# A change to a kernel

A Trainium2 kernel in raw Bass. Each change is traced through the code before it is run; then its result is given, and at the end why.

## The inputs

From the reference program:

~~~python
kernel_name = 'mk_sandwich_d1_jaxref_r4_667b44'
~~~

The reference program's inputs, by name, type and shape:

~~~text
L0_attn_x: float32 [2, 2048, 256]
L0_attn_Wq: float32 [1024, 256]
L0_attn_Wk: float32 [1024, 256]
L0_attn_Wv: float32 [1024, 256]
L0_attn_Wa: float32 [1024, 256]
L0_attn_ba: float32 [1024]
L0_attn_Wb: float32 [16, 256]
L0_attn_bb: float32 [16]
L0_attn_Wg: float32 [16, 256]
L0_attn_bg: float32 [16]
L0_attn_WaR: float32 [1024, 256]
L0_attn_baR: float32 [1024]
L0_attn_Wo: float32 [256, 1024]
L0_attn_ln_w: float32 [256]
L0_attn_ln_b: float32 [256]
L0_ffn_router_w: float32 [64, 256]
L0_ffn_e_bias: float32 [64]
L0_ffn_Wg: float32 [64, 256, 128]
L0_ffn_Wu: float32 [64, 256, 128]
L0_ffn_Wd: float32 [64, 128, 256]
L0_ffn_SWg: float32 [256, 256]
L0_ffn_SWu: float32 [256, 256]
L0_ffn_SWd: float32 [256, 256]
~~~

## The kernel

This version passes the check below. Parts that the changes do not touch are left out, as marked.

~~~python
# ... lines 1 to 4 stand in the diff
ALU = mybir.AluOpType
ACT = mybir.ActivationFunctionType
F32 = mybir.dt.float32
AX_X = mybir.AxisListType.X
P = 128
C = 64
NB = 6
NW = 2
# ... lines 13 to 16 left out
E = 64
# ... lines 18 to 21 left out
TILES = 320
TABLE = TILES * P + P
BLOCKS = 32
X_RING = 6
Y_RING = 3
ROW = 256 + 1
TAIL = 5600
PACK = 2 * 257 + 256
# ... lines 30 to 36 left out
def order_of_jobs(n, chunks):
    front, route = n + 1 < chunks, n >= 1
    def two(kind):
        return [(kind, "0"), (kind, "1")]
    def free(kind):
        return [("free", kind + "0"), ("free", kind + "1")]
    ends = [("A", f"{g}{h}") for g, h in STREAMS] * front
    if n < 0:
        return ends + two("V")
# ... lines 46 to 52 stand in the diff
    def __init__(self, chunks):
        self.chunks = chunks
        self.engine, self.emptied, self.done, self.before = {}, {}, {}, {}
        self.place = {}
        for table, banks in ((SMALL, range(NB)), (WIDE, range(NB, NB + NW))):
            seen, user = collections.Counter(), {}
            signalled, ready = 0, collections.deque(banks)
            for n in range(-1, chunks):
                for kind, i in order_of_jobs(n, chunks):
# ... lines 62 to 70 left out
                    self.before[n, name] = user.get(bank)
                    self.emptied[n, name] = seen[table[kind]]
# ... lines 73 to 84 stand in the diff
    stored = sum(blank_before(m + 1) - blank_before(m) for m in range(n % 3, n + 1, 3))
    eng.wait_ge(t.sem[f"blank{n % 3}_stored"], 16 * stored)
def need(eng, t, name, value):
    if value > 0:
        eng.wait_ge(t.sem[name], value)
def wait_done(eng, t, o, n, name):
    eng.wait_ge(t.sem["front_mm" if o.engine[n, name][0] else "mm_done"], o.done[n, name])
def wait_emptied(eng, t, o, n, name):
    front, engine = o.engine[n, name]
    if engine == "out":
        eng.wait_ge(t.sem["out_emptied"], o.emptied[n, name])
    else:
        eng.wait_ge(t.sem["front_" + engine if front else engine + "_emptied"], o.emptied[n, name])
class Tensors:
    pass
def semaphores(nc, ctx, names):
    sems = {n: ctx.enter_context(nc.semaphore(n)) for n in names}
    return sems, [sems[n] for n in names]
def alloc_shared(nc, ctx):
    t = Tensors()
    def sb(name, shape, dtype=F32):
        return ctx.enter_context(nc.sbuf_tensor(name, shape, dtype))
    t.ident = sb("ident", [P, P])
    t.ps = [ctx.enter_context(nc.psum_tensor(f"bank{i}", [P, 512], F32)) for i in range(8)]
    names = ["consts_loaded", "x_loaded", "x_res_loaded",
             "mm_done", "front_mm", "dve_emptied", "act_emptied", "out_emptied", "front_dve", "front_act",
             "dve_link", "act_link", "ln_var_ready", "ln_guess_ready", "xhat_ready", "x2_made", "y_normed", "res_ready",
             "keys_squared", "norm_ready", "bg_exp_ready", "beta_ready", "key_ready",
             "coef_ready", "act_diag", "pool_diag", "restart_ready", "queries_made",
             "N_ready", "T_ready", "inv_s_ready", "inv_r_ready", "B_ready", "BR_ready", "PR_flipped", "PR_done", "O_flipped", "O_begun", "O_done",
             "scan_done", "log_ready", "dec_ready", "plus_made", "states_ready", "pool_link", "xf_ready",
# ... lines 116 to 123 stand in the diff
    t.sem, t.sems = semaphores(nc, ctx, names)
    return t
def alloc_tail(nc, ctx, t):
    def sb(name, shape, dtype=F32):
        return ctx.enter_context(nc.sbuf_tensor(name, shape, dtype))
# ... lines 129 to 132 left out
    take = carve(t.tail, TAIL)
# ... lines 134 to 137 left out
    t.shg, t.shu, t.shd = (take(512).rearrange("p (k n) -> p k n", n=256) for i in range(3))
    t.sh_sig, t.sh_h, t.sh_y = take(2 * P), take(2 * P), take(256)
    t.upper, t.ones_sq = take(P), take(P)
    t.rw = take(2 * E).rearrange("p (k n) -> p k n", n=E)
    (t.sel, t.sel_sum, t.place, t.score, t.sfc, t.work, t.page_at, t.room, t.page_top, t.total, t.rank, t.fresh,
     t.shift, pages0, pages1) = (take(E) for i in range(15))
    t.pages = [pages0, pages1]
    t.place8 = take(TOP)
    t.e_bias, t.top = take(E), take(E).rearrange("p (g n) -> p g n", n=8)
    t.gsum, t.gtop, t.grep, t.gmask = (take(8) for i in range(4))
    t.wsum = take(2)
# ... lines 149 to 159 stand in the diff
    t.bg_bias = sb("bg_bias", [P, 2, 16])
    t.lnw, t.lnb = sb("lnw", [P, 2]), sb("lnb", [P, 2])
    t.eye = sb("eye", [P, C])
# ... lines 163 to 182 stand in the diff
    t.pq = sb("pq", [P, 2, 16, C])
    t.rqplus = sb("rqplus", [P, 16, C])
    t.V, t.KRt = sb("V", [P, 16, C]), sb("KRt", [P, 16, C])
    t.bgz = sb("bgz", [P, 2, 16])
    t.beta = [sb(f"beta{i}", [P, 2, 16]) for i in range(2)]
    t.L = [sb("L_s", [P, 16, C]), sb("L_r", [P, 16, C])]
    t.T, t.N, t.Z = (sb(n, [P, 32, Q]) for n in ("T", "N", "Z"))
    t.D = t.T
    t.tri, t.step = sb("tri", [P, Q, Q]), sb("step", [P, 256])
    t.inv = [sb("inv_s", [P, 16, C]), sb("inv_r", [P, 16, C])]
    t.pqT = sb("pqT", [P, 16, 2, C])
    t.rqT = sb("rqT", [P, 16, C])
    t.kT = [sb("kT_s", [P, 16, C]), sb("kT_r", [P, 16, C])]
    t.B, t.U = sb("B", [P, 16, C]), sb("U", [P, 16, C])
    t.BR = sb("BR", [P, 16, C])
def alloc_weights(nc, ctx, t):
    t.more = ctx.enter_context(nc.sbuf_tensor("more", [P, 544], F32))
    t.tile_expert = ctx.enter_context(nc.sbuf_tensor("tile_expert", [1, 3 * P], I32))
    t.w = ctx.enter_context(nc.sbuf_tensor("w", [P, E, PACK], F32))
def alloc_experts(t):
    take = carve(t.tail, TAIL)
    t.x_slot = [take(ROW) for i in range(X_RING)]
    t.y_slot = [take(256) for i in range(Y_RING)]
    t.xT_slot, t.h_slot, t.hT_slot, t.sig_slot = ([take(n) for i in range(3)] for n in (2 * P, P, P, P + 1))
    t.term = [take(256) for i in range(4)]
    t.x2_row = take(256)
    take = carve(t.more, 544)
    t.total_row = [take(256) for i in range(2)]
    t.share, t.fin_stats, t.fin_mv, t.fin_tmp = take(8), take(6), take(2), take(2)
# ... lines 212 to 253 left out
    link(nc.vector.match_replace(out=t.grep[:], in_to_replace=t.gtop[:], in_values=t.gsum[:], imm_value=-BIG))
# ... lines 255 to 257 left out
def route_best(nc, t, link):
    link(nc.vector.max(t.gtop[:], t.sfc[:]))
    link(nc.vector.match_replace(out=t.work[:], in_to_replace=t.gtop[:], in_values=t.sfc[:], imm_value=-BIG))
    link(nc.vector.tensor_scalar(t.sel[:], t.work[:], -BIG, None, ALU.is_equal))
    nc.vector.tensor_tensor(t.sel_sum[:], t.sel_sum[:], t.sel[:], ALU.add).then_inc(t.sem["sel_ready"], 1)
def route_weights(nc, t, link, row):
    link(nc.vector.tensor_tensor(t.work[:], t.sel[:], t.score[:], ALU.mult))
# ... lines 265 to 274 stand in the diff
    link(nc.vector.scalar_tensor_tensor(out=t.shift[:], in0=after[:], scalar=float(P), in1=t.page_top[:],
                                        op0=ALU.mult, op1=ALU.subtract))
    nc.vector.tensor_tensor(t.rank[:], t.rank[:], t.page_at[:], ALU.add)
    link(nc.vector.tensor_tensor(t.place[:], t.place[:], t.shift[:], ALU.mult))
    nc.vector.tensor_tensor(t.shift[:], t.shift[:], t.fresh[:], ALU.mult)
    link(nc.vector.tensor_tensor(t.place[:], t.place[:], t.rank[:], ALU.add))
    nc.vector.scalar_tensor_tensor(out=t.room[:], in0=t.fresh[:], scalar=float(P), in1=t.room[:],
                                   op0=ALU.mult, op1=ALU.add)
    link(nc.vector.scalar_tensor_tensor(out=t.place[:], in0=t.place[:], scalar=1.0, in1=t.sel[:],
                                        op0=ALU.add, op1=ALU.mult))
    link(nc.vector.tensor_tensor(t.page_at[:], t.page_at[:], t.shift[:], ALU.add))
    nc.vector.scalar_tensor_tensor(out=t.page_top[:], in0=t.page_at[:], scalar=float(P), in1=t.room[:],
                                   op0=ALU.add, op1=ALU.add)
# ... lines 288 to 297 left out
def wait_scattered(eng, t, count, which=range(TOP)):
# ... lines 299 to 316 left out
        mm = nc.tensor.matmul(ps[:, 0:256], t.sh_h[:, P * half:P * half + P], t.shd[:, half, :],
                              start=(half == 0), stop=(half == 1))
    return mm
def rank_matmuls(nc, t, ps):
    nc.tensor.matmul(ps[:, 0:E], t.upper[:, :], t.sel[:], start=True, stop=True)
    return nc.tensor.matmul(ps[:, E:2 * E], t.ones_sq[:, :], t.sel_sum[:], start=True, stop=True)
# ... lines 323 to 341 left out
        mm = nc.tensor.matmul(ps[:, 256 * m:256 * m + 256], t.ones_pair[:, :],
                              squares[:, 512 * i + 256 * m:512 * i + 256 * m + 256], start=True, stop=True)
    return mm
def key_norms(nc, t, link, sums):
    link(nc.scalar.activation(sums, sums, ACT.Ln, bias=t.tiny[:, 1:2]))
# ... lines 347 to 366 left out
def attention(nc, t, chunks, X, d):
    o = Order(chunks)
    with nc.Block() as block:
# ... lines 370 to 373 left out
        def _(sp):
            def blank_pages(n, begin, end):
                for i in range(begin, end):
                    sp.dma_start(d.table[P * i + 1:P * i + P + 1, :], t.blank[:, :]).then_inc(
                        t.sem[f"blank{n % 3}_stored"], 16)
            for n in range(chunks):
                front, route, ahead = flags(n)
                first = blank_before(n)
                blank_pages(n, first, (3 * first + blank_before(n + 1)) // 4)
                if ahead:
# ... lines 384 to 389 stand in the diff
                    sp.dma_start(t.x_res[C * b:C * b + C, :], X(n, b)).then_inc(t.sem["x_res_loaded"], 16)
                blank_pages(n, (3 * first + blank_before(n + 1)) // 4, (first + blank_before(n + 1)) // 2)
                sp.wait_ge(t.sem["N_ready"], n + 1)
                blank_pages(n, (first + blank_before(n + 1)) // 2, blank_before(n + 1))
                sp.wait_ge(t.sem["sh_ready"], n + 1)
                sp.dma_start(d.sh(n), t.sh_y[:, :]).then_inc(t.sem["sh_stored"], 16)
            sp.wait_ge(t.sem["x_loaded"], 32 * (chunks - 2))
            for n in range(chunks - 3, chunks):
# ... lines 398 to 403 stand in the diff
            def begin(n, name):
                if o.before[n, name]:
                    wait_emptied(pe, t, o, *o.before[n, name])
                return o.bank(t, n, name)
            def four(banks, unit, pairs, first=True, last=True, whole=False, rows=range(8), flip=0):
                for i in rows:
                    for m, (lhsT, rhs) in enumerate(pairs):
                        begin, end = m == 0, m == len(pairs) - 1
                        if whole:
                            begin, end = first and i == rows[0] and begin, last and i == rows[-1] and end
# ... lines 414 to 438 left out
                mm.then_inc(t.sem["front_mm"], 1)
# ... lines 440 to 457 left out
            for n in range(chunks):
                front, route, ahead = flags(n)
# ... lines 460 to 464 left out
                    mm.then_inc(t.sem["front_mm"], 1)
# ... lines 466 to 477 left out
                    gate_matmuls(nc, t, ps).then_inc(t.sem["front_mm"], 1)
# ... lines 479 to 497 left out
                mm.then_inc(t.sem["front_mm"], 1)
# ... lines 499 to 503 left out
                mm.then_inc(t.sem["front_mm"], 1)
# ... lines 505 to 512 left out
                        norm_matmul(nc, t, ps, i).then_inc(t.sem["front_mm"], 1)
                ps = begin(n, "SG")
                shared_up(nc, t, ps).then_inc(t.sem["front_mm"], 1)
                O, PR = both(n, "O"), both(n, "PR")
# ... lines 517 to 523 left out
                four(PR, mixed, keys, first=False, last=False, whole=True, rows=(0, 2, 4, 6))[1].then_inc(t.sem["O_begun"], 1)
                def second_product(g):
                    wait_emptied(pe, t, o, n, f"Z{g}")
                    ps = begin(n, f"X{g}")
                    for u in range(16):
                        for j in range(2):
                            top = slice(C * j, C * j + Q)
                            mm = nc.tensor.matmul(ps[top, Q * u:Q * u + Q], t.T[top, 16 * g + u, :],
                                                  t.Z[top, 16 * g + u, :], start=True, stop=True)
                    mm.then_inc(t.sem["mm_done"], 1)
# ... lines 534 to 543 left out
                second_product(0)
                pe.wait_ge(t.sem["B_ready"], n + 1)
# ... lines 546 to 555 stand in the diff
                wait_emptied(pe, t, o, n, "SG")
                shared_down(nc, t, ps).then_inc(t.sem["front_mm"], 1)
                wait_emptied(pe, t, o, n, "X1")
# ... lines 559 to 572 stand in the diff
                for hp in range(8):
                    rows = t.V[:, at_out(hp):at_out(hp) + 2, :].rearrange("p b n -> p (b n)")
                    mm = nc.tensor.matmul(ps[:, 0:256], rows, t.wo[:, hp, :], start=(hp == 0), stop=(hp == 7))
                mm.then_inc(t.sem["mm_done"], 1)
                if front:
# ... lines 578 to 580 left out
        def _(dve):
            links = [0]
            def link(ins):
                links[0] += 1
                ins.then_inc(t.sem["dve_link"], 1)
                dve.wait_ge(t.sem["dve_link"], links[0])
            def mm(n, name):
                wait_done(dve, t, o, n, name)
                return o.bank(t, n, name)
# ... lines 590 to 592 left out
            def masked(n):
                dve.wait_ge(t.sem["coef_ready"], o.base("coef_ready", n + 1))
# ... lines 595 to 597 left out
                                            ALU.mult).then_inc(t.sem["dve_emptied"], 1)
# ... lines 599 to 603 left out
            for n in range(chunks):
                front, route, ahead = flags(n)
# ... lines 606 to 624 left out
                                            ALU.subtract).then_inc(t.sem["dve_emptied"], 1)
# ... lines 626 to 637 left out
                                            ALU.mult).then_inc(t.sem["dve_emptied"], 1)
# ... lines 639 to 642 left out
                                            ALU.mult).then_inc(t.sem["dve_emptied"], 1)
# ... lines 644 to 660 left out
                    dve.wait_ge(t.sem["PR_done"], 2 * n + h + 1)
                    ps = o.bank(t, n, f"PR{h}")
                    nc.vector.tensor_tensor(r, by_mixed(t.V, h), in_pairs(ps),
                                            ALU.subtract).then_inc(t.sem["dve_emptied"], 1)
# ... lines 665 to 669 left out
                if route:
                    dve.wait_ge(t.sem["sel_ready"], o.base("sel_ready", n + 1))
                    route_weights(nc, t, link, t.xrow[n % 2])
                dve.wait_ge(t.sem["O_begun"], n + 1)
                for h in range(2):
                    ps = mm(n, f"SU{h}")
                    nc.vector.tensor_tensor(by_pair(t.S, h), in_pairs(ps), by_pair(t.S, h),
                                            ALU.add).then_inc(t.sem["dve_emptied"], 1)
                if front:
# ... lines 679 to 681 left out
                    dve.wait_ge(t.sem["dec_ready"], 2 * n + 2)
# ... lines 683 to 687 left out
                for h in range(2):
                    ps = mm(n, f"RU{h}")
                    nc.vector.tensor_tensor(by_pair(t.R, h), in_pairs(ps), by_pair(t.R, h),
                                            ALU.add).then_inc(t.sem["dve_emptied"], 1)
                ps = mm(n, "OUT")
                dve.wait_ge(t.sem["x2_stored"], 16 * n + 16)
                nc.vector.tensor_tensor(t.y[:], ps[:, 0:256], t.res[n % 3][:], ALU.add).then_inc(t.sem["dve_emptied"], 1)
# ... lines 695 to 707 stand in the diff
                    route_record(nc, t, link, n)
                    count_pages(nc, t, n, link)
                wait_emptied(dve, t, o, n, "OUT")
        @block.scalar
        def _(act):
            links = [0]
            def link(ins):
                links[0] += 1
                ins.then_inc(t.sem["act_link"], 1)
                act.wait_ge(t.sem["act_link"], links[0])
            def mm(n, name):
                wait_done(act, t, o, n, name)
                return o.bank(t, n, name)
            def empty(n, name, dst):
                ps = mm(n, name)
                nc.scalar.copy(dst, blk(ps[:, :])).then_inc(t.sem["act_emptied"], 1)
            def front_copy(n, name, dst):
                ps = mm(n, name)
                nc.scalar.copy(dst, blk(ps[:, :])).then_inc(t.sem["front_act"], 1)
# ... lines 727 to 740 left out
            def exp_gate(n, gate):
                for i in range(2):
                    ps = mm(n, f"{'ar'[gate]}{i}")
                    for m in range(4):
                        hp = 4 * i + m
                        ins = nc.scalar.activation(t.z[:, gate, P * hp:P * hp + P], ps[:, P * m:P * m + P], ACT.Exp,
                                                   bias=t.neg_bias[:, gate, hp:hp + 1], scale=-1.0)
                    ins.then_inc(t.sem["front_act"], 1)
# ... lines 749 to 754 left out
                nc.scalar.activation(t.c[:, gate, :, :], t.c[:, gate, :, :], ACT.Exp).then_inc(t.sem["dec_ready"], 1)
# ... lines 756 to 758 left out
            def decay_state(n, g, state):
                for h in range(2):
                    wait_emptied(act, t, o, n, f"{'SR'[g]}U{h}")
# ... lines 762 to 775 left out
            for n in range(chunks):
                front, route, ahead = flags(n)
                norms = o.base("ln_var_ready", n)
                need(act, t, "queries_made", o.base("queries_made", n))
                if front:
                    exp_gate(n, 0)
# ... lines 782 to 792 stand in the diff
                    nc.scalar.activation(t.beta[(n + 1) % 2][:], t.bgz[:], ACT.Exp, scale=-1.0).then_inc(t.sem["beta_ready"], 1)
                    log_gate(n, 0)
                if front:
# ... lines 796 to 798 left out
                    need(act, t, "plus_made", o.base("plus_made", n))
                    nc.scalar.activation(t.norms[:], t.k[:].rearrange("p u n -> p (u n)"),
                                         ACT.Square).then_inc(t.sem["keys_squared"], 1)
                ps = mm(n, "RT")
                nc.scalar.copy(t.xfs[:], ps[:, 0:2 * P].rearrange("p (k n) -> p k n", n=P)).then_inc(t.sem["front_act"], 1)
                if ahead:
                    layer_norm(1, norms + 4, t.xhat[:, :], t.res[(n + 2) % 3][:, :]).then_inc(t.sem["xhat_ready"], 1)
# ... lines 806 to 808 left out
                nc.scalar.activation(t.score[:], ps[:, 0:E], ACT.Exp, scale=-1.0).then_inc(t.sem["front_act"], 1)
# ... lines 810 to 812 left out
                if front:
                    front_copy(n, "q0", t.q[:, half[0], :])
                    front_copy(n, "q1", t.q[:, half[1], :])
                    for i in range(2):
                        ps = mm(n, f"NS{i}")
                        nc.scalar.activation(t.norms[:, 512 * i:512 * i + 512], ps[:, :], ACT.Relu,
                                             bias=t.tiny[:, 0:1]).then_inc(t.sem["front_act"], 1)
                    wait_emptied(act, t, o, n, "NS1")
                    key_norms(nc, t, link, t.norms[:])
                if n >= 1:
                    wait_emptied(act, t, o, n - 1, "SG")
                shared_hidden_on_scalar(nc, act, t, link, mm(n, "SG"))
                act.wait_ge(t.sem["N_ready"], n + 1)
# ... lines 826 to 853 stand in the diff
                nc.scalar.copy(t.sh_y[:], ps[:, 0:256]).then_inc(t.sem["front_act"], 1)
                wait_emptied(act, t, o, n, "SD")
                act.sem_inc(t.sem["sh_ready"], 1)
                for h in range(2):
                    empty(n, f"W{h}", t.B[:, half[h], :])
                for h in range(2):
                    act.wait_ge(t.sem["O_done"], 2 * n + h + 1)
                    nc.scalar.copy(t.V[:, half[h], :], blk(o.bank(t, n, f"O{h}")[:, :])).then_inc(t.sem["out_emptied"], 1)
# ... lines 862 to 871 left out
        def _(pool):
# ... lines 873 to 881 left out
            for n in range(chunks):
                front, route, ahead = flags(n)
# ... lines 884 to 916 left out
def first_front(nc, t, X, d, consts, late):
    with nc.Block() as block:
# ... lines 919 to 963 left out
                pool.wait_ge(t.sem["dec_ready"], g + 1)
# ... lines 965 to 974 left out
            def link(ins):
                links[0] += 1
                ins.then_inc(t.sem["dve_link"], 1)
                dve.wait_ge(t.sem["dve_link"], links[0])
# ... lines 979 to 982 left out
                    dve.wait_ge(t.sem["front_mm"], 1)
# ... lines 984 to 997 left out
                    dve.wait_ge(t.sem["front_mm"], 1 + 2 * gate + i + 1)
# ... lines 999 to 1001 left out
                        bc(t.gate_bias[:, gate, 4 * i:4 * i + 4], P), ALU.add).then_inc(t.sem["front_dve"], 1)
# ... lines 1003 to 1007 left out
            dve.wait_ge(t.sem["front_mm"], 10)
# ... lines 1009 to 1014 left out
            dve.wait_ge(t.sem["dec_ready"], 2)
# ... lines 1016 to 1022 left out
            mm.then_inc(t.sem["front_mm"], 1)
# ... lines 1024 to 1031 left out
                    mm.then_inc(t.sem["front_mm"], 1)
# ... lines 1033 to 1038 left out
                mm.then_inc(t.sem["front_mm"], 1)
            pe.wait_ge(t.sem["late_loaded"], 16 * len(late))
            pe.wait_ge(t.sem["front_dve"], 4)
            gate_matmuls(nc, t, t.ps[2]).then_inc(t.sem["front_mm"], 1)
            pe.wait_ge(t.sem["keys_squared"], 1)
            for i in range(2):
                norm_matmul(nc, t, t.ps[i], i).then_inc(t.sem["front_mm"], 1)
        @block.scalar
        def _(act):
            links = [0]
            def link(ins):
                links[0] += 1
                ins.then_inc(t.sem["act_link"], 1)
                act.wait_ge(t.sem["act_link"], links[0])
# ... lines 1053 to 1062 left out
            act.wait_ge(t.sem["front_mm"], 1)
# ... lines 1064 to 1069 left out
                act.wait_ge(t.sem["front_dve"], 2 * gate + 2)
                link(nc.scalar.activation(t.z[:, gate, :], t.z[:, gate, :], ACT.Exp, scale=-1.0))
                nc.scalar.activation(t.z[:, gate, :], t.z[:, gate, :], ACT.Ln, bias=1.0).then_inc(t.sem["log_ready"], 1)
            for h in range(2):
                act.wait_ge(t.sem["front_mm"], 5 + h + 1)
                ins = nc.scalar.copy(t.k[:, half[h], :], blk(t.ps[4 + h][:, :]))
            ins.then_inc(t.sem["front_act"], 1)
            for h in range(2):
                act.wait_ge(t.sem["front_mm"], 7 + h + 1)
                ins = nc.scalar.copy(t.q[:, half[h], :], blk(t.ps[6 + h][:, :]))
            ins.then_inc(t.sem["front_act"], 1)
            for gate in range(2):
                act.wait_ge(t.sem["scan_done"], gate + 1)
                link(nc.scalar.activation(t.dec[:, gate, :, :], t.c[:, gate, :, :], ACT.Exp, scale=-1.0))
                nc.scalar.activation(t.c[:, gate, :, :], t.c[:, gate, :, :], ACT.Exp).then_inc(t.sem["dec_ready"], 1)
            act.wait_ge(t.sem["front_mm"], 10)
# ... lines 1086 to 1088 left out
            for i in range(2):
                act.wait_ge(t.sem["front_mm"], 11 + i)
# ... lines 1091 to 1093 left out
def last_tile(nc, t, d, chunks):
    before, row = t.xrow[(chunks - 1) % 2], t.xrow[chunks % 2]
# ... lines 1096 to 1103 stand in the diff
            def link(ins):
                links[0] += 1
                ins.then_inc(t.sem["dve_link"], 1)
                dve.wait_ge(t.sem["dve_link"], links[0])
# ... lines 1108 to 1114 left out
            nc.vector.tensor_tensor(t.y[:], t.x_res[:], t.y[:], ALU.add).then_inc(t.sem["x2_made"], 1)
# ... lines 1116 to 1120 left out
            route_best(nc, t, link)
            dve.wait_ge(t.sem["sel_ready"], 1)
# ... lines 1123 to 1129 stand in the diff
            link(nc.vector.tensor_copy(t.order_i[:], t.page_order[:]))
            nc.vector.tensor_scalar(t.tab_i[:], t.order_i[:], E - 1, None, ALU.bitwise_and).then_inc(t.sem["tab_ready"], 1)
# ... lines 1132 to 1134 left out
        def _(act):
            links = [0]
            def link(ins):
                links[0] += 1
                ins.then_inc(t.sem["act_link"], 1)
                act.wait_ge(t.sem["act_link"], links[0])
# ... lines 1141 to 1147 left out
            nc.scalar.dma_start(d.x2(chunks), t.y[:, :]).then_inc(t.sem["x2_stored"], 16)
            act.wait_ge(t.sem["front_mm"], 1)
            nc.scalar.copy(t.xfs[:], t.ps[0][:, 0:2 * P].rearrange("p (k n) -> p k n", n=P)).then_inc(
                t.sem["front_act"], 1)
            act.wait_ge(t.sem["front_mm"], 2)
            nc.scalar.activation(t.score[:], t.ps[1][:, 0:E], ACT.Exp, scale=-1.0).then_inc(t.sem["front_act"], 1)
            act.wait_ge(t.sem["front_mm"], 3)
# ... lines 1155 to 1159 left out
            act.wait_ge(t.sem["front_mm"], 5)
# ... lines 1161 to 1168 left out
        def _(pe):
# ... lines 1170 to 1172 left out
            mm.then_inc(t.sem["front_mm"], 1)
# ... lines 1174 to 1176 left out
            mm.then_inc(t.sem["front_mm"], 1)
            shared_up(nc, t, t.ps[3]).then_inc(t.sem["front_mm"], 1)
            pe.wait_ge(t.sem["sel_ready"], 1)
            rank_matmuls(nc, t, t.ps[2]).then_inc(t.sem["front_mm"], 1)
            pe.wait_ge(t.sem["sh_h_ready"], 1)
            shared_down(nc, t, t.ps[5]).then_inc(t.sem["front_mm"], 1)
# ... lines 1183 to 1191 left out
def experts(nc, t, d, out):
    T_bank, gu_bank, hT_bank, y_bank = (0, 1), (2, 3, 4), 5, (6, 7)
# ... lines 1194 to 1199 left out
    with nc.Block() as block:
        @block.sync
        def _(sp):
# ... lines 1203 to 1209 stand in the diff
                if 0 <= i < TILES:
                    sp.wait_ge(t.sem["y_ready"], i + 1)
                    sp.dma_start(d.y_table[P * i + 1:P * i + P + 1, :], t.y_slot[i % Y_RING]).then_inc(
                        t.sem[f"y_stored{i % Y_RING}"], 16)
                b = block_at(s, 24)
                if b is not None:
                    sp.wait_ge(t.sem["fin_done"], b + 1)
                    for s2 in range(2):
                        sp.dma_start(out[s2, C * b:C * b + C, :], t.total_row[b % 2][C * s2:C * s2 + C, :]).then_inc(
                            t.sem[f"out_stored{b % 2}"], 16)
                b = block_at(s, 10)
                if b is not None:
                    if b >= 2:
                        sp.wait_ge(t.sem[f"out_stored{b % 2}"], 32 * (b // 2))
                    sp.dma_start(t.total_row[b % 2], d.sh(b + 1)).then_inc(t.sem[f"sh_loaded{b % 2}"], 16)
                b = block_at(s, 16)
                if b is not None:
                    need(sp, t, "fin_done", b)
                    sp.dma_start(t.x2_row, d.x2(b + 1)).then_inc(t.sem["x2_loaded"], 16)
            for j in range(2):
                sp.wait_ge(t.sem[f"out_stored{j}"], 32 * (BLOCKS // 2))
# ... lines 1231 to 1238 left out
                        pool.wait_ge(t.sem["pair_added"], m - 1)
# ... lines 1240 to 1246 left out
        def _(pe):
# ... lines 1248 to 1251 left out
                    pe.wait_ge(t.sem["xT_ready"], i - 1)
# ... lines 1253 to 1255 left out
                mm.then_inc(t.sem["xT_done"], 1)
            def weights(i, begin, n):
                return t.w[:, bass.ds(expert[i], 1), begin:begin + n].rearrange("p o k -> p (o k)")
            def gate_up(i):
                expert[i] = pe.value_load(t.tile_expert[0:1, i:i + 1], min_val=0, max_val=E - 1)
                pe.wait_ge(t.sem["xT_ready"], i + 1)
                if i >= 3:
                    pe.wait_ge(t.sem["h_ready"], i - 2)
# ... lines 1264 to 1267 left out
                mm.then_inc(t.sem["gu_done"], 1)
            def turn(i):
                pe.wait_ge(t.sem["h_ready"], i + 1)
                if i >= 1:
                    pe.wait_ge(t.sem["hT_ready"], i)
                nc.tensor.transpose(t.ps[hT_bank][:, 0:P], t.h_slot[i % 3][:, :], t.ident[:, :]).then_inc(
                    t.sem["hT_done"], 1)
            def down(i):
                pe.wait_ge(t.sem["hT_ready"], i + 1)
                if i >= 2:
                    pe.wait_ge(t.sem["y_ready"], i - 1)
                nc.tensor.matmul(t.ps[y_bank[i % 2]][:, 0:256], t.hT_slot[i % 3][:, :], weights(i, 514, 256),
                                 start=True, stop=True).then_inc(t.sem["y_done"], 1)
            for s in range(TILES + 5):
# ... lines 1282 to 1288 stand in the diff
                    down(s - 5)
                if 4 <= s <= TILES + 3:
                    turn(s - 4)
        @block.scalar
        def _(act):
            links = [0]
            def link(ins):
                links[0] += 1
                ins.then_inc(t.sem["sig_link"], 1)
                act.wait_ge(t.sem["sig_link"], links[0])
            def copy_x(i):
                act.wait_ge(t.sem["xT_done"], i + 1)
                if i >= 3:
                    act.wait_ge(t.sem["gu_done"], i - 2)
                nc.scalar.copy(t.xT_slot[i % 3][:, :], t.ps[T_bank[i % 2]][:, 0:256]).then_inc(t.sem["xT_ready"], 1)
            def sigmoid(i):
                act.wait_ge(t.sem["gu_done"], i + 1)
                if i >= 3:
                    act.wait_ge(t.sem["h_ready"], i - 2)
                sig = t.sig_slot[i % 3]
                link(nc.scalar.activation(sig, t.ps[gu_bank[i % 3]][:, 0:P + 1], ACT.Exp, scale=-1.0))
                link(nc.scalar.activation(sig, sig, ACT.Ln, bias=1.0))
                nc.scalar.activation(sig, sig, ACT.Exp, scale=-1.0).then_inc(t.sem["sig_ready"], 1)
            def copy_h(i):
                act.wait_ge(t.sem["hT_done"], i + 1)
                if i >= 3:
                    act.wait_ge(t.sem["y_done"], i - 2)
                nc.scalar.copy(t.hT_slot[i % 3][:, :], t.ps[hT_bank][:, 0:P]).then_inc(t.sem["hT_ready"], 1)
# ... lines 1317 to 1332 left out
        def _(dve):
            links = [0]
            def link(ins):
                links[0] += 1
                ins.then_inc(t.sem["fin_link"], 1)
# ... lines 1338 to 1351 stand in the diff
                    dve.wait_ge(t.sem[f"y_stored{i % Y_RING}"], 16 * (i // Y_RING))
                nc.vector.tensor_scalar(t.y_slot[i % Y_RING], t.ps[y_bank[i % 2]][:, 0:256],
                                        t.share[:, i % 8:i % 8 + 1], None, ALU.mult).then_inc(t.sem["y_ready"], 1)
            def add_pair(b, p):
                m = TOP // 2 * b + p
                term, other, total = t.term[2 * (m % 2)], t.term[2 * (m % 2) + 1], t.total_row[b % 2]
# ... lines 1358 to 1361 left out
                nc.vector.tensor_tensor(total, total, term, ALU.add).then_inc(t.sem["pair_added"], 1)
                dve.wait_ge(t.sem["pair_added"], m + 1)
# ... lines 1364 to 1366 left out
            def output(b):
                total = t.total_row[b % 2]
                dve.wait_ge(t.sem["fin_guess"], b + 1)
                dve.wait_ge(t.sem["fin_var"], b + 1)
# ... lines 1371 to 1377 stand in the diff
                    weigh(s - 3)
                b = block_at(s, 17)
# ... lines 1380 to 1388 left out
def clear(nc, sems):
    nc.gpsimd.dma_reset(range(sems[0].num, sems[-1].num + 1))
    nc.gpsimd.sem_clear(range(sems[0].num, sems[-1].num + 1))
    nc.all_engine_barrier()
def carve(tensor, size):
    at = [0]
    def take(n):
        begin, at[0] = at[0], at[0] + (n + 7) // 8 * 8
        assert begin + n <= size
        return tensor[:, begin:begin + n]
    return take
class Dram:
    pass
def program(nc, a, out):
    chunks = a["x"].shape[1] // C
    Xv = a["x"].rearrange("b (n t) d -> n b t d", t=C)
    d = Dram()
    d.x2_rows, d.sh_rows = (nc.dram_tensor(n, ((chunks + 1) * P, 256), F32, kind="Internal").ap() for n in ("x2_rows", "sh_rows"))
    d.table, d.y_table = (nc.dram_tensor(n, (TABLE, k), F32, kind="Internal").ap() for n, k in (("table", ROW), ("y_table", 256)))
    d.tab = nc.dram_tensor("tile_table", (1, 3 * P), I32, kind="Internal").ap()
    d.wpack, d.zeros = a["wpack"], a["blank"]
    d.x2, d.sh = (lambda n, rows=rows: rows[P * n:P * n + P, :] for rows in (d.x2_rows, d.sh_rows))
    def X(n, b):
        return Xv[n, b]
# ... lines 1413 to 1433 stand in the diff
        clear(nc, t.sems)
def layouts(np, d):
# ... lines 1436 to 1442 left out
    wv = kt(f("L0_attn_Wv")).reshape(P, 2, 8, 2, C)
    a["wv"] = wv.transpose(0, 1, 3, 2, 4).reshape(P, 2, 2, 512)
    wo = f("L0_attn_Wo").T.reshape(2, 2, 2, P, 256)
    wo = np.stack([wo[:, 0], np.roll(wo[:, 1], C, axis=2)], axis=1).reshape(8, P, 256)
# ... lines 1447 to 1460 left out
    rw = f("L0_ffn_router_w").reshape(E, 2, P, 1)
# ... lines 1462 to 1467 left out
    a["tile_of"] = tiles.astype(np.float32)
    a["blank"] = np.zeros((P, ROW), np.float32)
    r, c = np.arange(C)[:, None], np.arange(C)[None, :]
    two = lambda m: np.concatenate([m, m]).astype(np.float32)
# ... lines 1472 to 1491 left out
~~~

## The check

Each version is built for the chip and then run in the instruction-level simulator with its race detector on. The run must end, and the outputs must be finite and agree with the reference within bounds. A version can fail by a data race, a semaphore race, a deadlock, NaN or inf, wrong values, a read of memory that it has not written, or a refusal by the build. The simulator fills memory that was never written with NaN and refuses most reads of bytes that still belong to an earlier tile.

## Change 1, to the kernel above

~~~diff
--- before.py
+++ after.py
@@ -1,4 +1,5 @@
 import collections
+import math
 from contextlib import ExitStack
 import concourse.bass as bass
 from concourse import mybir
@@ -46,7 +47,7 @@
     jobs = [("XT", "")] * front + two("KS") + two("a") * front + two("KR") + two("r") * front + [("BG", "")] * front
     jobs += [("PQ", str(i)) for i in range(4)] + two("k") * front + [("RT", "")] + two("RQ") + [("RL", "")]
     jobs += [("KT", f"{g}{h}") for g in range(2) for h in range(2)] + two("q") * front + two("NS") * front + [("SG", "")]
-    jobs += two("O") + two("PR") + two("Z") + [("X", "0")] + two("U") + free("PR") + [("X", "1")] + two("SU")
+    jobs += two("O") + two("PR") + two("Z") + [("X", "0")] + two("U") + [("X", "1")] + free("PR") + two("SU")
     jobs += [("SD", "")] + two("W") + free("O") + two("RU") + [("RK", "")] * route + [("OUT", "")] + ends + two("V") * front
     return jobs
 class Order:
@@ -73,12 +74,17 @@
                     self.place[n, name], user[bank] = bank, (n, name)
                     if kind not in HELD:
                         ready.append(bank)
+        for n in range(chunks):
+            self.emptied[n, "Z1"], self.emptied[n, "X0"] = self.emptied[n, "X0"], self.emptied[n, "Z1"]
     def bank(self, t, n, name):
         return t.ps[self.place[n, name]]
     def base(self, name, n):
         front, routed, ahead = min(n, self.chunks - 1), max(n - 1, 0), min(n, self.chunks - 2)
         return {"res_ready": ahead, "xhat_ready": ahead, "ln_var_ready": 2 * n + 2 * ahead, "plus_made": front,
                 "queries_made": front, "coef_ready": 4 * front, "sel_ready": routed}[name]
+EARLY = [(0, 4), (4, 8), (8, 12), (12, 16), (16, 18), (62, 64)]
+def load_experts(eng, t, d, begin, end, sem):
+    eng.dma_start(t.w[:, begin:end, :], d.wpack[begin:end].rearrange("e p k -> p e k")).then_inc(t.sem[sem], 16)
 def blank_before(n):
     return min(40 * n, TILES) if n < 2 else min(64 + 8 * n, TILES)
 def wait_blank(eng, t, n):
@@ -116,8 +122,8 @@
              "x2_stored", "sh_stored", "sh_ready", "sel_ready", "rec_ready",
              "late_loaded", "zeros_stored", "tiny_ready",
              "sh_sig_ready", "sh_h_ready", "tab_stored", "tab_loaded", "tab_ready", "blank0_stored", "blank1_stored", "blank2_stored",
-             "w_loaded", "xT_done", "gu_done", "hT_done", "y_done", "xT_ready", "sig_ready", "h_ready", "hT_ready", "y_ready",
-             "sig_link", "h_link", "y_stored0", "y_stored1", "y_stored2", "gathered0", "gathered1", "pair_added",
+             "w_loaded", "w_early", "xT_done", "gu_done", "hT_done", "y_done", "xT_ready", "sig_ready", "h_ready", "hT_ready", "y_ready",
+             "share_taken", "sig_link", "h_link", "y_stored0", "y_stored1", "y_stored2", "gathered0", "gathered1", "pair_added",
              "sh_loaded0", "sh_loaded1", "x2_loaded", "fin_link", "fin_var", "fin_guess", "fin_done", "out_stored0", "out_stored1"]
     names += [f"scattered{k}" for k in range(TOP)]
     names += [f"row_loaded{i}" for i in range(X_RING)]
@@ -149,11 +155,20 @@
     t.page_seen = take(3 * E).rearrange("p (k n) -> p k n", n=E)
     t.page_hit = take(3 * E).rearrange("p (k n) -> p k n", n=E)
     t.tile_of, t.page_order = take(3), take(3)
-def alloc_attention(nc, ctx, t):
+def alloc_attention(t):
+    take = carve(t.w[:, :, :].rearrange("p e k -> p (e k)"), E * PACK)
     def sb(name, shape):
-        return ctx.enter_context(nc.sbuf_tensor(name, shape, F32))
+        ap = take(math.prod(shape[1:]))
+        if len(shape) == 3:
+            return ap.rearrange("p (a b) -> p a b", b=shape[2])
+        if len(shape) == 4:
+            return ap.rearrange("p (a b c) -> p a b c", b=shape[2], c=shape[3])
+        return ap
     t.wq, t.wk, t.wa, t.war = (sb(n, [P, 2, 1024]) for n in ("wq", "wk", "wa", "war"))
     t.wv = sb("wv", [P, 2, 2, 512])
+    t.z = sb("z", [P, 2, 1024])
+    t.k, t.q = sb("k", [P, 16, C]), sb("q", [P, 16, C])
+    t.norms = sb("norms", [P, 1024])
     t.wo = sb("wo", [P, 8, 256])
     t.wbg = sb("wbg", [P, 2, 2, 16])
     t.gate_bias = sb("gate_bias", [P, 2, 8])
@@ -163,20 +178,17 @@
     t.neg_strict = sb("neg_strict", [P, C])
     t.neg_bias = sb("neg_bias", [P, 2, 8])
     t.pq_mask = sb("pq_mask", [P, 2, C])
-    t.restart = ctx.enter_context(nc.sbuf_tensor("restart", [P, 1024], mybir.dt.bfloat16))
+    t.restart = sb("restart", [P, 512]).bitcast(mybir.dt.bfloat16)
     t.ones_pair = sb("ones_pair", [P, P])
-    t.norms = sb("norms", [P, 1024])
     t.blank = sb("blank", [P, ROW])
     t.S, t.R = sb("S", [P, 16, C]), sb("R", [P, 16, C])
     t.x_new = sb("x_new", [P, 256])
     t.res = [sb(f"res{i}", [P, 256]) for i in range(3)]
     t.xhat = sb("xhat", [P, 256])
     t.xnT = sb("xnT", [P, 2, P])
-    t.z = sb("z", [P, 2, 1024])
     t.c = sb("c", [P, 2, 16, C])
     t.dec = t.z[:].rearrange("p g (u n) -> p g u n", n=C)
     t.dec_end = [sb(f"dec_end{i}", [P, 2, 16]) for i in range(2)]
-    t.k, t.q = sb("k", [P, 16, C]), sb("q", [P, 16, C])
     t.kplus_both = sb("kplus", [P, 2, 1024])
     t.kplus = [t.kplus_both[:, g, :].rearrange("p (u n) -> p u n", n=C) for g in range(2)]
     t.kminus = [t.c[:, 0, :, :], t.c[:, 1, :, :]]
@@ -265,10 +277,11 @@
     link(nc.vector.tensor_reduce(t.wsum[:, 0:1], t.work[:], AX_X, ALU.add))
     link(nc.vector.tensor_scalar(t.wsum[:, 1:2], t.wsum[:, 0:1], 1e-20, 1.0 / SCALE, ALU.add, ALU.mult))
     link(nc.vector.reciprocal(row[:, 256:257], t.wsum[:, 1:2]))
-def route_pages(nc, t, link, ps, n):
+def route_ranks(nc, t, link, ps):
+    link(nc.vector.tensor_copy(t.total[:], ps[:, E:2 * E]))
+    return nc.vector.tensor_tensor(t.rank[:], ps[:, 0:E], t.total[:], ALU.add)
+def route_pages(nc, t, link, n):
     before, after = t.pages[(n + 1) % 2], t.pages[n % 2]
-    link(nc.vector.tensor_copy(t.total[:], ps[:, E:2 * E]))
-    nc.vector.tensor_tensor(t.rank[:], ps[:, 0:E], t.total[:], ALU.add)
     link(nc.vector.tensor_tensor(t.fresh[:], t.total[:], t.room[:], ALU.is_gt))
     link(nc.vector.tensor_tensor_scan(after[:], t.ones_sq[:, 0:E], t.fresh[:], before[:, E - 1:E], ALU.mult, ALU.add))
     nc.vector.tensor_tensor(t.place[:], t.rank[:], t.room[:], ALU.is_ge)
@@ -384,6 +397,11 @@
                     need(sp, t, "res_ready", o.base("res_ready", n))
                     for b in range(2):
                         sp.dma_start(t.x_new[C * b:C * b + C, :], X(n + 2, b)).then_inc(t.sem["x_loaded"], 16)
+                if n == chunks - 1:
+                    wait_done(sp, t, o, n - 1, "V1")
+                    sp.wait_ge(t.sem["queries_made"], o.base("queries_made", n))
+                    for begin, end in EARLY:
+                        load_experts(sp, t, d, begin, end, "w_early")
                 sp.wait_ge(t.sem["x2_made"], n + 1)
                 sp.dma_start(d.x2(n), t.y[:, :]).then_inc(t.sem["x2_stored"], 16)
                 for b in range(2):
@@ -398,6 +416,7 @@
                 wait_blank(sp, t, n)
             sp.wait_ge(t.sem["x_res_loaded"], 32 * chunks)
             sp.wait_ge(t.sem["x2_stored"], 16 * chunks)
+            sp.wait_ge(t.sem["w_early"], 16 * len(EARLY))
             sp.wait_ge(t.sem["sh_stored"], 16 * chunks)
         @block.tensor
         def _(pe):
@@ -546,10 +565,10 @@
                 wait_emptied(pe, t, o, n, "X0")
                 pe.wait_ge(t.sem["inv_s_ready"], n + 1)
                 crossed(n, "U", mixed, [(of(t.inv[0]), of(t.B))])
+                second_product(1)
                 wait_emptied(pe, t, o, n, "U1")
                 for ins in four(PR, mixed, [(of_pq(0), of(t.U, at_mixed))], first=False, whole=True):
                     ins.then_inc(t.sem["PR_done"], 1)
-                second_product(1)
                 crossed(n, "SU", pair, [(of(t.kT[0], at_pair), of(t.U, at_mixed))])
                 four(O, out_unit, [(of(t.U, at_mixed), of_pq(1))], first=False, last=False, whole=True)
                 ps = begin(n, "SD")
@@ -559,14 +578,14 @@
                 pe.wait_ge(t.sem["inv_r_ready"], n + 1)
                 pe.wait_ge(t.sem["BR_ready"], 2 * n + 2)
                 crossed(n, "W", mixed, [(of(t.inv[1]), of(t.BR))])
+                if route:
+                    ps = begin(n, "RK")
+                    pe.wait_ge(t.sem["sel_ready"], o.base("sel_ready", n + 1))
+                    rank_matmuls(nc, t, ps).then_inc(t.sem["front_mm"], 1)
                 wait_emptied(pe, t, o, n, "W1")
                 for ins in four(O, out_unit, [(of(t.B, at_mixed), of(t.rqT, at_pair))], first=False, whole=True):
                     ins.then_inc(t.sem["O_done"], 1)
                 crossed(n, "RU", pair, [(of(t.kT[1], at_pair), of(t.B, at_mixed))])
-                if route:
-                    ps = begin(n, "RK")
-                    pe.wait_ge(t.sem["sel_ready"], o.base("sel_ready", n + 1))
-                    rank_matmuls(nc, t, ps).then_inc(t.sem["front_mm"], 1)
                 ps = begin(n, "OUT")
                 for h in range(2):
                     wait_emptied(pe, t, o, n, f"O{h}")
@@ -695,13 +714,12 @@
                 if front:
                     wait_emptied(dve, t, o, n, "q1")
                     nc.vector.tensor_tensor(t.pq[:, 1, :, :], t.q[:], t.dec[:, 0, :, :], ALU.mult)
-                    nc.vector.tensor_tensor(t.rqplus[:], t.q[:], t.dec[:, 1, :, :], ALU.mult)
-                    nc.vector.tensor_copy(t.dec_end[(n + 1) % 2][:], t.dec[:, :, :, C - 1]).then_inc(t.sem["queries_made"], 1)
+                    nc.vector.tensor_tensor(t.rqplus[:], t.q[:], t.dec[:, 1, :, :], ALU.mult).then_inc(t.sem["queries_made"], 1)
                 if front:
                     masked(n)
                 if route:
-                    route_pages(nc, t, link, mm(n, "RK"), n)
-                    dve.sem_inc(t.sem["front_dve"], 1)
+                    route_ranks(nc, t, link, mm(n, "RK")).then_inc(t.sem["front_dve"], 1)
+                    route_pages(nc, t, link, n)
                 if route:
                     if n >= 2:
                         wait_scattered(dve, t, n - 1)
@@ -782,11 +800,12 @@
                 layer_norm(2, norms + 1, t.y[:, :], t.y[:, :]).then_inc(t.sem["y_normed"], 1)
                 for h in range(2):
                     empty(n, f"KR{h}", even_odd(t.KRt, h))
+                if front:
+                    exp_gate(n, 1)
                 layer_norm(3, norms + 2, t.xrow[n % 2][:, 0:256], t.y[:, :]).then_inc(t.sem["xf_ready"], 1)
                 if ahead:
                     layer_norm(0, norms + 3, t.res[(n + 2) % 3][:, :], t.x_new[:, :]).then_inc(t.sem["res_ready"], 1)
                 if front:
-                    exp_gate(n, 1)
                     gate_exp(nc, t, mm(n, "BG")).then_inc(t.sem["front_act"], 1)
                     wait_emptied(act, t, o, n, "BG")
                     link(nc.scalar.activation(t.bgz[:], t.bgz[:], ACT.Ln, bias=1.0))
@@ -826,28 +845,32 @@
                 def inverse_diagonal(q):
                     r = slice(Q * q, Q * q + Q)
                     return nc.scalar.copy(t.inv[0][r, :, Q * (q % 2):Q * (q % 2) + Q], t.N[r, 0:16, :])
-                inverse_diagonal(0)
-                inverse_diagonal(1)
-                for g in range(2):
+                def first_product(g):
                     ps = mm(n, f"Z{g}")
                     for j in range(2):
                         r = slice(C * j, C * j + Q)
                         ins = nc.scalar.copy(t.Z[r, 16 * g:16 * g + 16, :], ps[r, :].rearrange("p (u n) -> p u n", n=Q))
                     ins.then_inc(t.sem["act_emptied"], 1)
-                inverse_diagonal(2)
-                inverse_diagonal(3).then_inc(t.sem["inv_s_ready"], 1)
                 def lower_block(g):
                     ps = mm(n, f"X{g}")
                     for j in range(2):
                         r = slice(C * j, C * j + Q)
                         ins = nc.scalar.copy(t.inv[g][r, :, Q:2 * Q], ps[r, :].rearrange("p (u n) -> p u n", n=Q))
                     ins.then_inc(t.sem["act_emptied"], 1)
+                inverse_diagonal(0)
+                inverse_diagonal(1)
+                first_product(0)
+                inverse_diagonal(2)
+                inverse_diagonal(3).then_inc(t.sem["inv_s_ready"], 1)
                 lower_block(0)
+                first_product(1)
                 for h in range(2):
                     empty(n, f"U{h}", t.U[:, half[h], :])
                 if front:
                     decays(n, 0)
                     decays(n, 1)
+                    act.wait_ge(t.sem["dec_ready"], 2 * n + 2)
+                    link(nc.scalar.copy(t.dec_end[(n + 1) % 2][:], t.dec[:, :, :, C - 1]))
                 lower_block(1)
                 ps = mm(n, "SD")
                 need(act, t, "sh_stored", 16 * n)
@@ -1096,8 +1119,8 @@
     with nc.Block() as block:
         @block.sync
         def _(sp):
-            for e in range(0, E, 4):
-                sp.dma_start(t.w[:, e:e + 4, :], d.wpack[e:e + 4].rearrange("e p k -> p e k")).then_inc(t.sem["w_loaded"], 16)
+            for e in range(18, 62, 4):
+                load_experts(sp, t, d, e, e + 4, "w_loaded")
         @block.vector
         def _(dve):
             links = [0]
@@ -1123,7 +1146,8 @@
             route_weights(nc, t, link, row)
             dve.wait_ge(t.sem["front_mm"], 4)
             wait_scattered(dve, t, 1)
-            route_pages(nc, t, link, t.ps[2], chunks)
+            route_ranks(nc, t, link, t.ps[2])
+            route_pages(nc, t, link, chunks)
             route_record(nc, t, link, chunks)
             link(count_pages(nc, t, chunks, link))
             link(nc.vector.tensor_reduce(t.page_order[:], t.page_seen[:], AX_X, ALU.add))
@@ -1203,7 +1227,8 @@
             for s in range(last + 8):
                 if s < TILES:
                     if s >= X_RING:
-                        sp.wait_ge(t.sem["h_ready"], s - X_RING + 1)
+                        sp.wait_ge(t.sem["xT_done"], s - X_RING + 1)
+                        sp.wait_ge(t.sem["share_taken"], s - X_RING + 1)
                     sp.dma_start(t.x_slot[s % X_RING], d.table[P * s + 1:P * s + P + 1, :]).then_inc(
                         t.sem[f"row_loaded{s % X_RING}"], 16)
                 i = s - 9
@@ -1282,7 +1307,7 @@
                 if s < TILES:
                     transpose(s)
                 if s == 2:
-                    pe.wait_ge(t.sem["w_loaded"], 16 * (E // 4))
+                    pe.wait_ge(t.sem["w_loaded"], 16 * 11)
                 if 2 <= s <= TILES + 1:
                     gate_up(s - 2)
                 if s >= 5:
@@ -1338,14 +1363,18 @@
                 dve.wait_ge(t.sem["fin_link"], links[0])
             def hidden(i):
                 dve.wait_ge(t.sem["sig_ready"], i + 1)
-                dve.wait_ge(t.sem[f"row_loaded{i % X_RING}"], 16 * (i // X_RING + 1))
-                x, sig, h, ps = t.x_slot[i % X_RING], t.sig_slot[i % 3], t.h_slot[i % 3], t.ps[gu_bank[i % 3]]
-                nc.vector.tensor_tensor(t.share[:, i % 8:i % 8 + 1], sig[:, 0:1], x[:, 256:257], ALU.mult)
+                dve.wait_ge(t.sem["share_taken"], i + 1)
+                sig, h, ps = t.sig_slot[i % 3], t.h_slot[i % 3], t.ps[gu_bank[i % 3]]
+                nc.vector.tensor_tensor(t.share[:, i % 8:i % 8 + 1], sig[:, 0:1], t.share[:, i % 8:i % 8 + 1], ALU.mult)
                 if i >= 3:
                     dve.wait_ge(t.sem["hT_done"], i - 2)
                 nc.vector.tensor_tensor(h[:, :], ps[:, 1:P + 1], sig[:, 1:P + 1], ALU.mult).then_inc(t.sem["h_link"], 1)
                 dve.wait_ge(t.sem["h_link"], i + 1)
                 nc.vector.tensor_tensor(h[:, :], ps[:, P + 1:2 * P + 1], h[:, :], ALU.mult).then_inc(t.sem["h_ready"], 1)
+            def take_share(i):
+                dve.wait_ge(t.sem[f"row_loaded{i % X_RING}"], 16 * (i // X_RING + 1))
+                nc.vector.tensor_copy(t.share[:, i % 8:i % 8 + 1], t.x_slot[i % X_RING][:, 256:257]).then_inc(
+                    t.sem["share_taken"], 1)
             def weigh(i):
                 dve.wait_ge(t.sem["y_done"], i + 1)
                 if i >= Y_RING:
@@ -1371,7 +1400,11 @@
                 link(nc.vector.tensor_scalar(total, total, t.fin_mv[:, 0:1], t.fin_tmp[:, 1:2], ALU.subtract, ALU.mult))
                 dve.wait_ge(t.sem["x2_loaded"], 16 * (b + 1))
                 nc.vector.tensor_tensor(total, total, t.x2_row, ALU.add).then_inc(t.sem["fin_done"], 1)
+            for i in range(3):
+                take_share(i)
             for s in range(last):
+                if s + 3 < TILES:
+                    take_share(s + 3)
                 if s < TILES:
                     hidden(s)
                 if 3 <= s <= TILES + 2:
@@ -1413,21 +1446,20 @@
     with ExitStack() as whole:
         t = alloc_shared(nc, whole)
         alloc_tail(nc, whole, t)
-        with ExitStack() as ctx:
-            alloc_attention(nc, ctx, t)
-            consts = [(t.lnw[:], a["lnw"]), (t.lnb[:], a["lnb"]), (t.ident[:], a["ident"]), (t.wa[:], a["wa"]),
-                      (t.gate_bias[:], a["gate_bias"]), (t.war[:], a["war"]), (t.wk[:], a["wk"]), (t.wq[:], a["wq"]),
-                      (t.bg_bias[:], a["bg_bias"])]
-            late = [(t.wv[:], a["wv"]), (t.wo[:], a["wo"]), (t.wbg[:], a["wbg"]),
-                    (t.eye[:], a["eye"]), (t.neg_strict[:], a["neg_strict"]), (t.ones_pair[:], a["ones_pair"]),
-                    (t.pq_mask[:], a["pq_mask"]), (t.rw[:], a["rw"]), (t.e_bias[:], a["e_bias"]), (t.shg[:], a["shg"]),
-                    (t.shu[:], a["shu"]), (t.shd[:], a["shd"]), (t.upper[:], a["upper"]),
-                    (t.blank[:], a["blank"]), (t.tile_of[:], a["tile_of"])]
-            first_front(nc, t, X, d, consts, late)
-            clear(nc, t.sems)
-            attention(nc, t, chunks, X, d)
-            clear(nc, t.sems)
         alloc_weights(nc, whole, t)
+        alloc_attention(t)
+        consts = [(t.lnw[:], a["lnw"]), (t.lnb[:], a["lnb"]), (t.ident[:], a["ident"]), (t.wa[:], a["wa"]),
+                  (t.gate_bias[:], a["gate_bias"]), (t.war[:], a["war"]), (t.wk[:], a["wk"]), (t.wq[:], a["wq"]),
+                  (t.bg_bias[:], a["bg_bias"])]
+        late = [(t.wv[:], a["wv"]), (t.wo[:], a["wo"]), (t.wbg[:], a["wbg"]),
+                (t.eye[:], a["eye"]), (t.neg_strict[:], a["neg_strict"]), (t.ones_pair[:], a["ones_pair"]),
+                (t.pq_mask[:], a["pq_mask"]), (t.rw[:], a["rw"]), (t.e_bias[:], a["e_bias"]), (t.shg[:], a["shg"]),
+                (t.shu[:], a["shu"]), (t.shd[:], a["shd"]), (t.upper[:], a["upper"]),
+                (t.blank[:], a["blank"]), (t.tile_of[:], a["tile_of"])]
+        first_front(nc, t, X, d, consts, late)
+        clear(nc, t.sems)
+        attention(nc, t, chunks, X, d)
+        clear(nc, t.sems)
         alloc_experts(t)
         last_tile(nc, t, d, chunks)
         experts(nc, t, d, out)
~~~

### Trace

1. Hunks in order.
- Imports add `math`.
- `order_of_jobs`: `X1` precedes `free("PR")`, which changes the small-bank rotation.
- `Order`: `emptied` values of `Z1` and `X0` are swapped. `EARLY` and `load_experts` are new.
- Semaphores `w_early` and `share_taken` are added.
- `alloc_attention` carves every attention buffer out of `t.w`. `z`, `k`, `q`, `norms` move forward, and `restart` becomes a bitcast.
- `route_ranks` is split from `route_pages`.
- Sync queue: six early expert loads in the last chunk, with a closing wait.
- Tensor queue: `second_product(1)` before the PR group, RK before the O group.
- Vector: the `dec_end` copy is removed, `queries_made` moves, `front_dve` sits on the rank add.
- Scalar: `exp_gate(n, 1)` is earlier, Z/X copies are reordered, `dec_end` is copied here.
- `last_tile`: loads experts 18..61. `experts`: `share_taken`, new ring waits, `16 * 11`.
- `program`: `alloc_weights` precedes `alloc_attention`.

2. Emptied counts. The scalar queue copies Z0, X0, Z1, U0, U1, X1. The job order is Z0, Z1, X0, U0, U1, X1. If Z0 has count v, the job order gives Z1 v+1 and X0 v+2, and the swap gives X0 v+1 and Z1 v+2. That matches the queue. X1 comes after U in both orders.

3. Banks around X1. Four of six small banks are held by O and PR, and two rotate as A and B: Z0 A, Z1 B, X0 A, U0 B, U1 A, X1 B. The tensor queue issues X0, then U0 after Z1 is emptied. The scalar queue needs only X0 done before copying Z1, so no cycle forms there. X1 waits for U0's copy, and U0 is already issued. This closes.

4. Can SU1 hang? If SU follows X1 on the rotation it waits for X1's copy, which comes after `decays(n, 1)` and the `dec_ready` wait of `2 * n + 2`. The decays depend on scans whose place on the vector queue is left out, as are the tables SMALL and WIDE. Nothing printed makes a cycle, and no verdict is drawn from it.

5. RK now goes out before the O group and RU. It counts on `front_mm`, while RU and OUT count on `mm_done`, and O on `O_done`; the `front_mm` order SD, RK is kept. Its bank predecessor is awaited through `begin`. `route_ranks` links the `total` copy, then the add carries `front_dve`, so both PSUM reads precede the release. `place` reads `rank` after two linked operations. This closes.

6. `dec_end` on the scalar queue. It waits `dec_ready >= 2 * n + 2`, and chunk n brings two increments since the clear. The copy is linked before `lower_block(1)`. The early loads overwrite `z`, which `dec` aliases. They wait for V1 of chunk n-1, whose tensor queue earlier passed `wait_emptied(pe, t, o, n, "X1")`, so this scalar read has ended. `queries_made` covers the vector queue's products. Other reads of `k` by queues whose lines are left out are not judged.

7. Shares. `take_share` runs for 0, 1, 2, then s+3 before `hidden(s)`. `hidden(i)` needs `share_taken >= i+1`, met. `share` has 8 columns: tile s+3 reuses the column of tile s-5, already used by `weigh` in trip s-2. The row ring refill at s=6 waits for `xT_done >= 1` and `share_taken >= 1`, both readers of the slot. Expert loads: (62-18)/4 = 11, agreeing with `16 * 11`; six early loads are awaited before the clear.

8. Question: which attention buffers lie under the early experts? PACK is 770 floats, and `w` holds 64 × 770 = 49280. EARLY covers floats 0..13859 (experts 0..17) and 62 × 770 = 47740 up to 49279.
Carving, with each take rounded to 8: wq, wk, wa, war end at 8192; wv 10240; z 12288; k 13312; q 14336; norms 15360; wo 17408; wbg 17472; gate_bias 17488; bg_bias 17520; lnw and lnb 17536; eye 17600; neg_strict 17664; neg_bias 17680; pq_mask 17808; restart 18320; ones_pair 18448; blank (257 rounds to 264) 18712; S, R 20760; x_new 21016; three res 21784; xhat 22040; xnT 22296; c 24344; two dec_end 24408; kplus 26456.

9. Continuing: pq 28504; rqplus 29528; V, KRt 31576; bgz 31608; two beta 31672; L_s, L_r 33720. Q is 32, because four blocks `Q * q` span 128 partitions and two span C = 64. T, N, Z are 1024 each: 36792. tri 37816; step 38072; inv 40120; pqT 42168; rqT 43192; kT 45240; B 46264; U 47288; BR 48312.
The total fits under 49280, so `assert begin + n <= size` holds. The front range 0..13859 ends inside q and touches neither norms nor wo. The rear range starts at 47740, inside BR, which is 47288..48311. Expert 62 therefore overlaps BR's floats 452..1023, that is units 7 (partly) to 15. Expert 63 starts at 48510 and is free.

10. Is BR dead when the loads are issued? They are issued under `if n == chunks - 1`, after V1 of chunk n-1 and `queries_made`, before the `x2_made` wait. In that same last chunk the tensor queue executes `pe.wait_ge(t.sem["BR_ready"], 2 * n + 2)` and `crossed(n, "W", mixed, [(of(t.inv[1]), of(t.BR))])`. BR is thus produced and read in the last chunk, with no front condition. BR's writer may be in left-out lines, but the printed W reader is enough.

11. Does anything order that reader with the load? Before the load only conditions of chunk n-1 hold. After it, the sole wait is `sp.wait_ge(t.sem["w_early"], 16 * len(EARLY))` at the end of the sync queue, and the printed W path of the tensor queue never waits on `w_early`. The Trainium skill's page on DMA says that the completion semaphore is the ordering available, and that only its full count means that the data has landed. The DMA write to floats 47740..48311 and the W matmul's read are unordered on every schedule. Either W reads expert weights or expert 62 keeps pieces of BR.

12. The remaining new aliasing: expert loads in `last_tile` come after the clear's all-engine barrier, so 18..61 meet no attention access. `t.more` and `tail` are separate. This closes.

13. Weighing. The SU1 question and the `k` readers stay open only in unseen lines. The overlap of expert 62 with BR is fixed by the arithmetic of steps 8 and 9 and happens with the race detector on, before any output is compared. The forecast is a data race in SBUF between the early expert load and the last chunk's BR.

Verdict before the run: it fails with a data race (chance of passing: 8 in 100).

### Result

The version failed with a data race.

~~~text
RaceCondition: Single-core race (core 0)
WRITE(w) without proper synchronization with prior op WRITE(w) that updates w_early to 96, but this WRITE only waited on w_early >= 0. The prior op is SDMA packets on HWDGE queue of SP (qSPDynamicHW) engines 0,1,2,3,4,5,6,7,8,9,10,11,12,13,14,15 (#531 on engine 0).
Prior Instruction I-989 :  SP DMACopy out=[dt.float32@w_set+47740:[[49280, 128], [770, 2], [1, 770]]] in=[dt.float32@in_wpack_dram_set+6110720:[[770, 128], [98560, 2], [1, 770]]] queue=qSPDynamicHW mode=Copy oob_is_err=True cce_op=AluOpType.bypass single_packet=False ant_dge_precooked=True  update:S[w_early]+=16
Current Instruction I-39423 : DVE TensorTensor wait:S[PR_done]>=63 out=[dt.float32@w_set+47288:[[49280, 128], [256, 4], [192, 2], [1, 64]]] in=[dt.float32@w_set+29528:[[49280, 128], [256, 4], [192, 2], [1, 64]], dt.float32@bank1_set:[[512, 128], [1, 512]]] op=AluOpType.subtract  update:S[dve_emptied]++1
~~~

## Trying a fix

Steps 8 to 11 found this fault. `w_set+47740` with two experts of 770 floats is the `(62, 64)` entry of `EARLY`. `w_set+47288`, written by the DVE subtraction after `PR_done>=63`, is BR. Only expert 63, from 48510, is clear of it, so expert 62 must load after the barrier.

~~~diff
--- before.py
+++ after.py
@@ -83,5 +83,5 @@
         return {"res_ready": ahead, "xhat_ready": ahead, "ln_var_ready": 2 * n + 2 * ahead, "plus_made": front,
                 "queries_made": front, "coef_ready": 4 * front, "sel_ready": routed}[name]
-EARLY = [(0, 4), (4, 8), (8, 12), (12, 16), (16, 18), (62, 64)]
+EARLY = [(0, 4), (4, 8), (8, 12), (12, 16), (16, 18), (63, 64)]
 def load_experts(eng, t, d, begin, end, sem):
     eng.dma_start(t.w[:, begin:end, :], d.wpack[begin:end].rearrange("e p k -> p e k")).then_inc(t.sem[sem], 16)
@@ -1120,6 +1120,6 @@
         @block.sync
         def _(sp):
-            for e in range(18, 62, 4):
-                load_experts(sp, t, d, e, e + 4, "w_loaded")
+            for e in range(18, 63, 4):
+                load_experts(sp, t, d, e, min(e + 4, 63), "w_loaded")
         @block.vector
         def _(dve):
@@ -1308,5 +1308,5 @@
                     transpose(s)
                 if s == 2:
-                    pe.wait_ge(t.sem["w_loaded"], 16 * 11)
+                    pe.wait_ge(t.sem["w_loaded"], 16 * 12)
                 if 2 <= s <= TILES + 1:
                     gate_up(s - 2)
~~~

The early loads then cover floats 0 to 13859 and 48510 to 49279, and BR ends at 48311. Loads starting at 18, 22 up to 58, and then 62 alone, make twelve, so the wait becomes `16 * 12` and every expert is still loaded once. `EARLY` keeps six entries. The risk is a second fault that the race hid, likely in the last chunk or in the expert ring's new waits. No new space is taken, so a pass is more likely than not. Chance of passing: 80 in 100.

The patched version passed the check.

The pass confirms that the race goes away once expert 62 is loaded after the attention block and that twelve loads match `16 * 12`; the patched version was not run on a chip. This cures the fault: the early DMA no longer touches BR. It gives up the overlap of one expert's load with the last chunk and keeps the rest of the change. The try says that expert 62 "must load after the barrier". That is too strict: its load could also be issued earlier, behind a wait for the last use of BR.

## Why change 1 failed

A load may start early only into bytes whose last use is ordered before it. The rule comes from the message (no synchronization between two writes). Before the change, `alloc_weights` came after the attention buffers' `ExitStack` had closed, and every expert load followed `clear(nc, t.sems)`.

A chip could be harmed too (not run): BR may overwrite part of expert 62's weights, or the load may overwrite part of BR before the W matmul reads it. Only a load that lands after that read does no harm, and nothing orders it so.

The trace in hindsight. The forecast was right, and steps 8 to 11 decided it. The closing either-or of step 11 is too narrow: a load that lands after W's read harms neither buffer, though the race remains. Step 10 left the writer open ("BR's writer may be in left-out lines"). The subtract is printed, though the definition of `r` is not. Step 11 paired the load with the W matmul's read, while the message pairs it with the vector write of the same buffer.

The patched version keeps the bank order and the scalar `dec_end` copy, and its early loads still cover `k`. Its pass settles for the checker the SU1 doubt of step 4 and the `k` readers of step 6, both of which rested on left-out lines.

To carry over. When a load is started early into memory that now aliases live buffers, compute the offsets of both and, for every overlapped buffer, find its last writer and last reader, in whichever chunk they run, and the wait that orders the load after both.
